# Keep-warm matmuls on TensorE, a reordered token-list tail and a later static weight split

A Trainium2 kernel in raw Bass, reviewed for correctness before it was run.

## The reference

~~~python
import numpy as np
import jax
import jax.numpy as jnp
def _softmax(x, axis=-1):
    return jax.nn.softmax(x, axis=axis)
def _gelu(x):
    return jax.nn.gelu(x, approximate=True)
def _silu(x):
    return jax.nn.silu(x)
def _sigmoid(x):
    return jax.nn.sigmoid(x)
def _layernorm(x, axis=-1, eps=1e-05):
    m = jnp.mean(x, axis=axis, keepdims=True)
    v = jnp.var(x, axis=axis, keepdims=True)
    return (x - m) / jnp.sqrt(v + eps)
def _scatter_add(tgt, idx, src, axis=0):
    return tgt.at[idx].add(src)
def _segment_sum(src, seg, n):
    return jax.ops.segment_sum(src, seg, n)
kernel_name = 'mk_sandwich_d1_jaxref_r4_a9de32'
def setup_inputs(seed: int=0):
    np.random.seed(seed)
    _w = jnp.asarray
    def _L0_attn_setup():
        import jax, jax.numpy as jnp
        import numpy as np
        B, S, D, H = (2, 512, 512, 16)
        HD = D // H
        SCALE = 1.0 / np.sqrt(D).astype(np.float32)
        key = jax.random.key(seed)
        k1, k2, k3 = jax.random.split(key, 3)
        x = jax.random.normal(k1, (B, S, D), dtype=jnp.float32)
        W_qkv = jax.random.normal(k2, (3 * D, D), dtype=jnp.float32) * (1.0 / np.sqrt(D))
        W_proj = jax.random.normal(k3, (D, D), dtype=jnp.float32) * (1.0 / np.sqrt(D))
        return {'x': x, 'W_qkv': W_qkv, 'W_proj': W_proj}
    _L0_attn_in = _L0_attn_setup()
    def _L0_ffn_setup():
        import jax, jax.numpy as jnp
        import numpy as np
        B, S, D = (2, 512, 512)
        MOE_D = 352
        E = 16
        K = 6
        ALPHA = 0.001
        def _moe_forward(x, gate_w, w_gate, w_up, w_down):
            b, s, d = x.shape
            T = b * s
            h = x.reshape(T, d)
            logits = h @ gate_w.T
            scores = jax.nn.softmax(logits.astype(jnp.float32), axis=-1)
            topk_w, topk_idx = jax.lax.top_k(scores, K)
            cw = jnp.zeros((T, E), jnp.float32)
            cw = cw.at[jnp.arange(T)[:, None], topk_idx].add(topk_w)
            y = jnp.zeros((T, d), x.dtype)
            for e in range(E):
                g = h @ w_gate[e].T
                u = h @ w_up[e].T
                out = jax.nn.silu(g) * u @ w_down[e].T
                y = y + cw[:, e:e + 1].astype(x.dtype) * out
            counts = jnp.sum(jax.nn.one_hot(topk_idx.reshape(b, s * K), E, dtype=jnp.float32), axis=1)
            ce = counts * (E / (s * K))
            scores_bse = scores.reshape(b, s, E)
            aux = jnp.mean(jnp.sum(ce * scores_bse.mean(axis=1), axis=1)) * ALPHA
            return (y.reshape(b, s, d), aux)
        key = jax.random.key(seed)
        ks = jax.random.split(key, 5)
        sd = 1.0 / np.sqrt(D)
        sm = 1.0 / np.sqrt(MOE_D)
        return {'x': jax.random.normal(ks[0], (B, S, D), jnp.float32), 'gate_w': jax.random.normal(ks[1], (E, D), jnp.float32) * sd, 'w_gate': jax.random.normal(ks[2], (E, MOE_D, D), jnp.float32) * sd, 'w_up': jax.random.normal(ks[3], (E, MOE_D, D), jnp.float32) * sd, 'w_down': jax.random.normal(ks[4], (E, D, MOE_D), jnp.float32) * sm}
    _L0_ffn_in = _L0_ffn_setup()
    _d = {'L0_attn_x': _L0_attn_in['x'], 'L0_attn_W_qkv': _L0_attn_in['W_qkv'], 'L0_attn_W_proj': _L0_attn_in['W_proj'], 'L0_ffn_gate_w': _L0_ffn_in['gate_w'], 'L0_ffn_w_gate': _L0_ffn_in['w_gate'], 'L0_ffn_w_up': _L0_ffn_in['w_up'], 'L0_ffn_w_down': _L0_ffn_in['w_down']}
    _x0 = _d['L0_attn_x']
    _d['L0_attn_x'] = jax.random.normal(jax.random.fold_in(jax.random.key(seed), 1), (1, 2048, 512), dtype=_x0.dtype)
    del _x0
    return _d
def reference(L0_attn_x, L0_attn_W_qkv, L0_attn_W_proj, L0_ffn_gate_w, L0_ffn_w_gate, L0_ffn_w_up, L0_ffn_w_down):
    def _L0_attn_ref(x, W_qkv, W_proj):
        import jax, jax.numpy as jnp
        import numpy as np
        B, S, D, H = (2, 512, 512, 16)
        HD = D // H
        SCALE = 1.0 / np.sqrt(D).astype(np.float32)
        b, s, d = x.shape
        qkv = x @ W_qkv.T
        q, k, v = jnp.split(qkv, 3, axis=-1)
        q = q.reshape(b, s, H, HD).transpose(0, 2, 1, 3)
        k = k.reshape(b, s, H, HD).transpose(0, 2, 1, 3)
        v = v.reshape(b, s, H, HD).transpose(0, 2, 1, 3)
        attn = jnp.einsum('bhqd,bhkd->bhqk', q, k) * SCALE
        causal = jnp.tril(jnp.ones((s, s), dtype=bool))
        attn = jnp.where(causal[None, None], attn, -jnp.inf)
        probs = jax.nn.softmax(attn, axis=-1)
        out = jnp.einsum('bhqk,bhkd->bhqd', probs, v)
        out = out.transpose(0, 2, 1, 3).reshape(b, s, d)
        return out @ W_proj.T
    def _L0_ffn_ref(x, gate_w, w_gate, w_up, w_down):
        import jax, jax.numpy as jnp
        import numpy as np
        B, S, D = (2, 512, 512)
        MOE_D = 352
        E = 16
        K = 6
        ALPHA = 0.001
        def _moe_forward(x, gate_w, w_gate, w_up, w_down):
            b, s, d = x.shape
            T = b * s
            h = x.reshape(T, d)
            logits = h @ gate_w.T
            scores = jax.nn.softmax(logits.astype(jnp.float32), axis=-1)
            topk_w, topk_idx = jax.lax.top_k(scores, K)
            cw = jnp.zeros((T, E), jnp.float32)
            cw = cw.at[jnp.arange(T)[:, None], topk_idx].add(topk_w)
            y = jnp.zeros((T, d), x.dtype)
            for e in range(E):
                g = h @ w_gate[e].T
                u = h @ w_up[e].T
                out = jax.nn.silu(g) * u @ w_down[e].T
                y = y + cw[:, e:e + 1].astype(x.dtype) * out
            counts = jnp.sum(jax.nn.one_hot(topk_idx.reshape(b, s * K), E, dtype=jnp.float32), axis=1)
            ce = counts * (E / (s * K))
            scores_bse = scores.reshape(b, s, E)
            aux = jnp.mean(jnp.sum(ce * scores_bse.mean(axis=1), axis=1)) * ALPHA
            return (y.reshape(b, s, d), aux)
        y, _aux = _moe_forward(x, gate_w, w_gate, w_up, w_down)
        return y
    x = L0_attn_x
    x = x + _layernorm(_L0_attn_ref(_layernorm(x, axis=-1), L0_attn_W_qkv, L0_attn_W_proj), axis=-1)
    x = x + _layernorm(_L0_ffn_ref(_layernorm(x, axis=-1), L0_ffn_gate_w, L0_ffn_w_gate, L0_ffn_w_up, L0_ffn_w_down), axis=-1)
    return x
_drawn_inputs = setup_inputs
def setup_inputs(seed=0):
    import zlib
    import numpy as np
    out = dict(_drawn_inputs(seed))
    spreads = {}
    factors = {}
    for name, (base, spread) in spreads.items():
        noise = np.random.default_rng([zlib.crc32(name.encode()), seed]).standard_normal(out[name].shape)
        drawn = base * np.exp(spread * noise) if base else spread * noise
        out[name] = jnp.asarray(drawn.astype(out[name].dtype))
    for name, factor in factors.items():
        out[name] = (out[name] * factor).astype(out[name].dtype)
    return out
~~~

## The kernel before

This version passed the check below.

Parts that the change does not touch are left out, as marked.

~~~python
from contextlib import ExitStack
import numpy as np
import concourse.bass as bass
from concourse import mybir
F32 = mybir.dt.float32
F32R = mybir.dt.float32r
ALU = mybir.AluOpType
ACT = mybir.ActivationFunctionType
AX_X = mybir.AxisListType.X
P = 128
T, D, H = 2048, 512, 16
HD = D // H
E, F, TOPK = 16, 352, 6
KC = D // P
NT = T // P
NB = 512
NTB = T // NB
EPS = 1e-5
SCALE = float(1.0 / np.sqrt(D))
MASKED = -1e30
LOWEST = -3e38
VW = 2 * HD + 1
PIECE = 256
VPIECES = D // PIECE
QK_PIECES = 2 * D // PIECE
PIECE_UNITS = PIECE // P * NTB
QK_UNITS = QK_PIECES * PIECE_UNITS
CHUNKS = E * F // P
PAIRS = CHUNKS // 2
SPLITS = 6
GROUP = 32
NGROUPS = E * F // GROUP
GPE = F // GROUP
# ... lines 34 to 56 left out
PIECES = [(qb, kb) for qb in range(NT) for kb in range(qb // 4 + 1)]
NPC = len(PIECES)
QA = 12
NPC_A = sum(1 for qb, _ in PIECES if qb < QA)
K_ROWS, ROW_MAX = 3 * HD, 3 * HD
KQ_LOADS = 6
Q_NEAR = NT // 2
NPC_NEAR = sum(1 for qb, _ in PIECES if qb < Q_NEAR)
QK_ORDER = (2, 0, 3, 1)
MASK_STEPS = 7
QK_LOADS_AT = range(2, 3 + KC)
QK_RING = 4
# ... lines 69 to 80 left out
def head0_turned_at(n):
    return [part for part in "ab" if head0_ready(part) in head0_pieces(n - 1)]
def attention_constants(nc, pool, step, ident, ident_r, mask_q, mask_k, mask_f):
    count = [0]
    def make(ins):
        count[0] += 1
        ins.then_inc(step, 1)
        pool.wait_ge(step, count[0])
    make(nc.gpsimd.tensor_copy(ident_r[:], ident[:]))
    make(nc.gpsimd.memset(mask_f[:], 0.0))
# ... lines 91 to 97 left out
def embed_qkv(nc, ctx, space, x_dram, wqkv_dram, rows, v_all, ident, ln_consts, qk_dram, multi, stack1, early_landed,
              head0_max_landed, parked, masks):
    sb = lambda n, s, d: space.enter_context(nc.sbuf_tensor(n, s, d))
    pb = lambda n, s: space.enter_context(nc.psum_tensor(n, s, F32))
    spent = [place for places in parked for place in places]
    def sem(n):
        spent.append(ctx.enter_context(nc.semaphore(n)))
# ... lines 105 to 183 left out
    def pool_part(pool):
        nc.gpsimd.memset(ident[:], 0.0).then_inc(ident_made, 1)
        pool.wait_ge(ident_made, 1)
        nc.gpsimd.affine_select(out=ident[:], in_=ident[:], compare_op=ALU.not_equal, fill=1.0, base=0,
# ... lines 188 to 215 left out
        for q in range(1, QK_PIECES):
# ... lines 217 to 220 left out
            split(q, slice(0, KC))
        attention_constants(nc, pool, masks_step, ident, mask_f=xn[:, 0, 0:2 * P], **masks)
        for slot in range(2):
            pool.wait_ge(xT_copied[slot], 32 * NT // 2)
# ... lines 225 to 238 left out
    def act_part(act):
# ... lines 240 to 260 left out
        def unit_high(n, k, q, f, tb):
            act.wait_ge(unit_ready, n + 1)
            if n >= QK_RING:
                act.wait_ge(*parked_unit(n - QK_RING))
            nc.scalar.activation(qk_hi[n % QK_RING], qp[:, k, :], ACT.Copy).then_inc(unit_hi_done, 1)
        qk_units(unit_high)
    def dve_part(dve):
# ... lines 268 to 315 left out
        def unit_low(n, k, q, f, tb):
            dve.wait_ge(unit_hi_done, n + 1)
            nc.vector.tensor_tensor(qk_lo[n % QK_RING], qp[:, k, :], f32(qk_hi[n % QK_RING]),
                                    ALU.subtract).then_inc(unit_lo_done, 1)
            for i in head0_pieces(n):
# ... lines 321 to 329 left out
            nc.vector.reduce_max(part_max[:, qb, kb:kb + 1], vp[:, i % 2, 0:k1 - k0], AX_X).then_inc(piece_done, 1)
        def row_maxima(part):
            tiles = slice(0, QA) if part == "a" else slice(QA, NT)
            dve.wait_ge(piece_done, head0_ready(part) + 1)
            nc.vector.tensor_reduce(row_max[:, tiles], part_max[:, tiles, :], AX_X, ALU.max).then_inc(row_max_done, 1)
        def maxima_out(part):
            dst, n = (max_a, QA) if part == "a" else (max_b, NT - QA)
            dve.wait_ge(max_turned, 1 if part == "a" else 2)
            nc.vector.tensor_scalar(dst, tp[0:n, 0, 0, :], -1.0, None, ALU.mult).then_inc(max_out, 1)
        dve.wait_ge(tp_ready, NT)
        nc.vector.memset(part_max, LOWEST).then_inc(maxima_cleared, 1)
        dve.wait_ge(maxima_cleared, 1)
        qk_units(unit_low)
    def pe_part(pe):
        pe.wait_ge(ident_made, 2)
        def transpose_tile(t, k):
            pe.wait_ge(xn_ready, t + 1)
            if inside(t, -2, NT):
                pe.wait_ge(xt_lo_done, t - 1)
            for c in range(KC):
                last = nc.tensor.transpose(tp[:, k % 2, c, :], xn[:, k % 2, c * P:(c + 1) * P], ident[:])
            last.then_inc(tp_ready, 1)
        def values(t, k):
            if inside(t, 1, NT) and not at_first(t):
                transpose_tile(t + 1, k + 1)
            pe.wait_ge(xt_lo_done, t + 1)
            if inside(t, -2, NT):
                pe.wait_ge(v_lo_done, t - 1)
            for v in range(VPIECES):
                if at_first(t):
                    pe.wait_ge(wv_lo_done, v + 1)
                    if v == 1:
                        transpose_tile(1, 1)
                last = three_passes(nc, vp[:, k % 2, v * PIECE:(v + 1) * PIECE],
                                    lambda c: (xt_hi[:, k % 2, c], xt_lo[:, k % 2, c], w_hi[v][:, c], w_lo[v][:, c]), KC)
            last.then_inc(v_ready, 1)
        transpose_tile(0, 0)
        stepped(pe, 4, 2, 4, NT, values)
        def unit(n, k, q, f, tb):
            if n == 0:
                for slot in range(2):
                    pe.wait_ge(xT_copied[slot], 32 * NT // 2)
            pe.wait_ge(wqk_lo_done, KC + q)
            if n >= 2:
                pe.wait_ge(unit_lo_done, n - 1)
            cols, toks = slice(f * P, (f + 1) * P), slice(tb * NB, (tb + 1) * NB)
            pieces = list(head0_pieces(n - 1))
            for c in range(KC):
                last = three_passes(nc, qp[:, k, :],
                                    lambda c: (w_hi[slot_of(q)][:, c, cols], w_lo[slot_of(q)][:, c, cols],
                                               xT_hi[:, c, toks], xT_lo[:, c, toks]), KC, (c,))
                if c == KC - 1:
                    last.then_inc(unit_ready, 1)
# ... lines 383 to 387 left out
        def piece(i):
# ... lines 389 to 395 left out
            diagonal = k1 == (qb + 1) * P
            last = nc.tensor.matmul(vp[:, i % 2, 0:k1 - k0], multi[0:K_ROWS, 1, qb * P:(qb + 1) * P],
                                    multi[0:K_ROWS, 0, k0:k1], start=True, stop=not diagonal)
            if diagonal:
                last = nc.tensor.matmul(vp[:, i % 2, k1 - k0 - P:k1 - k0], masks["ident_r"][:], masks["mask_q"][:],
                                        start=False, stop=True)
            last.then_inc(piece_ready, 1)
        def turn_maxima(part):
# ... lines 404 to 407 left out
            else:
                pe.wait_ge(max_out, 1)
            nc.tensor.transpose(tp[0:hi - lo, 0, 0, :], row_max[:, lo:hi], ident[:]).then_inc(max_turned, 1)
        qk_units(unit)
    return (sync_part, pool_part, act_part, dve_part, pe_part), (unit_ready, unit_lo_done, head0_ones), spent
S_TILES = [(j, kp, 2 * P * max(0, kp - 2 * j)) for j in range(NTB) for kp in range(2 * j + 2)]
NS = len(S_TILES)
J_FIRST = [next(t for t, s in enumerate(S_TILES) if s[0] == j) for j in range(NTB)]
J_LAST = [max(t for t, s in enumerate(S_TILES) if s[0] == j) for j in range(NTB)]
LAG = 4
RING = 5
PIECES_AT = (0, 0, 0, 0, 0, 3, 3, 3, 3, 3, 2, 3, 2, 3, 2, 3, 3, 3, 2, 2)
PIECES_AT_FIRST = (1, 1, 1, 2, 2, 3, 3, 3, 3, 2, 1, 2, 1, 2, 2, 2, 2, 2, 3, 2)
# ... lines 421 to 427 left out
SHARED_AT = {3: "max_b", 6: 3, 9: 0, 15: 1, 16: "max_a", 18: 2}
FW = VW + 1
WHOLE, WHOLE_LAST = {10}, {7, 17, 18}
HI_DVE, HI_DVE_LAST = {2, 3}, {1, 2, 3, 4, 5, 8, 9, 11, 13, 15, 19}
LO_POOL, LO_POOL_LAST = set(range(NS)) - {0, 1, 2, 18, 19} - WHOLE, {0}
# ... lines 433 to 443 left out
def attention(nc, ctx, rows, v_all, ident, qk_dram, multi, stack1, early_landed, head0_max_landed, parked, masks, flat, wproj_dram,
              wgate_dram, wproj_landed, units, spent):
    sb = lambda n, s, d: ctx.enter_context(nc.sbuf_tensor(n, s, d))
    pb = lambda n, s: ctx.enter_context(nc.psum_tensor(n, s, F32))
    sem = lambda n: ctx.enter_context(nc.semaphore(n))
# ... lines 449 to 480 left out
    def heads(eng, head):
        head(0, 0, 0, True, False)
        with eng.Fori(0, (H - 2) // 2) as i:
            head(i * 2 + 1, 1, i, False, False)
            head(i * 2 + 2, 0, i + 1, False, False)
        head(H - 1, 1, (H - 1) // 2, False, True)
    def wait_hi(eng, h, t):
        tiles = hi_dve_tiles(h)
# ... lines 489 to 594 left out
    def dve_part(dve):
# ... lines 596 to 602 left out
        def row_maxima(h, part):
            tiles, count, done = ((slice(0, QA), NPC_A, row_max_a) if part == "a" else
                                  (slice(QA, NT), NPC, row_max_b))
            dve.wait_ge(piece_done, (h - 1) * NPC + count)
            nc.vector.tensor_reduce(row_max[:, tiles], part_max[:, tiles, :], AX_X, ALU.max).then_inc(done, 1)
        def maxima_out(h, part):
# ... lines 609 to 665 left out
    def pe_part(pe):
# ... lines 667 to 715 left out
        def scores(h, p, t):
# ... lines 717 to 719 left out
            for b in range(2):
# ... lines 721 to 726 left out
                if diagonal:
                    mask = mask_k[:, :] if b and not skipped else mask_k[:, P:2 * P]
                    last = nc.tensor.matmul(sp_[:, t % 2, b, first:first + mask.shape[1]], ident_r[:], mask,
                                            start=False, stop=True)
            last.then_inc(scores_ready, 1)
        def head(h, p, visit, first, last):
# ... lines 733 to 795 left out
def embed_attention(nc, x_dram, wqkv_dram, rows, v_all, ident, ln_consts, qk_dram, multi, stack1, early_landed,
                    head0_max_landed, masks, flat, wproj_dram, wgate_dram, wproj_landed):
    with ExitStack() as ctx, ExitStack() as early:
        parked = [[early.enter_context(nc.semaphore(f"qk_parked{q}{i}")) for i in range(QK_RING)] for q in range(3)]
        with ExitStack() as space:
            embed, units, spent = embed_qkv(nc, early, space, x_dram, wqkv_dram, rows, v_all, ident, ln_consts, qk_dram, multi,
                                            stack1, early_landed, head0_max_landed, parked, masks)
        attend, attended = attention(nc, ctx, rows, v_all, ident, qk_dram, multi, stack1, early_landed, head0_max_landed, parked,
                                     masks, flat, wproj_dram, wgate_dram, wproj_landed, units, spent)
    return embed, attend, attended
I32 = mybir.dt.int32
F16 = mybir.dt.float16
SLOTS = T // P
FORCED = 3
STAGED = 2
TILES = (T * TOPK + E * (P - 1)) // P
QUADS = -(-(T * TOPK // P - FORCED - 3 * E) // 4)
DOUBLES = (TILES - 4 * QUADS - E - FORCED) // 2
SINGLES = TILES - 4 * QUADS - 2 * DOUBLES - FORCED
assert SINGLES >= E
KINDS = ((4, 0, QUADS), (2, QUADS, QUADS + DOUBLES), (1, QUADS + DOUBLES, QUADS + DOUBLES + SINGLES))
LISTED = KINDS[-1][2]
BLOCKS = LISTED + FORCED
def spread():
    order = [1] * FORCED
    twice, spare = DOUBLES - QUADS, SINGLES - QUADS
    for g in range(QUADS):
        order += [4, 1] + [2] * (1 + (g < twice)) + [1] * (g < spare)
    assert all(order[FORCED:].count(n) == hi - lo for n, lo, hi in KINDS)
    return order
SIZE = spread()
FIRST = [sum(SIZE[:b]) for b in range(BLOCKS + 1)]
BLOCK_OF = [b for b in range(BLOCKS) for _ in range(SIZE[b])]
ENTRY = [LISTED + b if b < FORCED else
         next(lo for n, lo, hi in KINDS if n == SIZE[b]) + SIZE[FORCED:b].count(SIZE[b]) for b in range(BLOCKS)]
assert FIRST[BLOCKS] == TILES and sorted(ENTRY) == list(range(BLOCKS))
GU = KC * 2 * F
WCOLS = GU + 3 * D
HROW = D + E
STRIDE = SLOTS + 1
NO_SLOT = E * STRIDE
WINDOW = (E - TOPK + 1) * STRIDE
HCH = ((0, 128), (128, 128), (256, 96))
W_PARTS = tuple((c * 2 * F, (c + 1) * 2 * F) for c in range(KC)) + tuple((GU + c * D, GU + (c + 1) * D) for c in range(3))
GU_PARTS = KC
NP = len(W_PARTS)
CODE_BIT = 65536
KIND_AT = 32
JUST_UNDER = -(1.0 - 1e-5)
BATCHES = ((0, 4), (4, 8), (8, 12), (12, 16))
BATCH_OF = [b for b, (lo, hi) in enumerate(BATCHES) for _ in range(lo, hi)]
LOGITS_IN = tuple(hi + 2 for _, hi in BATCHES)
HOT_RING = 4
EDGES_POOL = (10, 13)
EDGE_ITEMS = [(s, k) for s in range(NT) if s not in EDGES_POOL for k in range(TOPK)]
LANE_ITEMS = [(s, k) for s in range(NT) for k in range(TOPK)]
EDGES_AT = {9: 6, 10: 6, 11: 6, 12: 6, 13: 6, 14: 5, 15: 6}
LANES_AT = {9: (3, 6), 10: (3, 6), 11: (3, 0), 12: (0, 5), 13: (3, 6), 14: (3, 4), 15: (3, 3)}
LISTS_AT = {10: 0, 11: 1, 12: 2, 13: 3, 14: 4, 15: 5}
LAST_PAIRS = ([(12, k) for k in range(TOPK)] + [(13, k) for k in range(3)] + [(14, k) for k in range(4)] + [(13, 3), (14, 4), (14, 5), (15, 0),
              (13, 4), (15, 1), (15, 2), (15, 3), (13, 5), (15, 4), (15, 5)])
LIST_ORDER = (0, 1, 2, 3, 4, 5, 6, 7, 8, 10, 9, 11, 12, 14, 13, 15)
FORCED_COLS = (FORCED - 1) * STRIDE + 1
SPLIT_AT = {3: (0, 1), 4: (2, 3), 5: (4, 5), 6: (6,)}
ZERO_AT = 5
GROUPS = ((0, 2), (2, 4), (4, 8), (8, 12), (12, 16))
STATS_ACT = (2, 4, 8, 12)
def by_dve(g):
    return [t for t in range(*GROUPS[g]) if t not in STATS_ACT]
def moments_before(g):
    return 2 * sum(len(by_dve(i)) for i in range(g))
LAST_LOADS = ((0, 1), (1, 2), (2, 3), (3, 4)) + tuple((t, t + 2) for t in range(4, NT - 2, 2)) + ((NT - 2, NT - 1), (NT - 1, NT))
LAST_LOAD_OF = [q for q, (lo, hi) in enumerate(LAST_LOADS) for _ in range(lo, hi)]
ID_RING, AHEAD = 12, 4
def split_plan():
    front, back = [{t: [] for t in range(TILES)} for _ in range(2)]
    for b in range(STAGED, BLOCKS):
        f, n, after_one = FIRST[b - 1], SIZE[b - 1], SIZE[b - 2] == 1
        for i in range(NP):
            if b == STAGED:
                back[f].append((b, i))
            elif b == FORCED:
                back[f + (i >= GU_PARTS)].append((b, i))
            elif n == 1:
                (front[f] if 2 <= i < GU_PARTS else back[f + (1 if i >= GU_PARTS else -1)]).append((b, i))
            elif i < GU_PARTS:
                back[f + (after_one and i >= (2 if n == 2 else 1))].append((b, i))
            else:
                back[f + 1 + (after_one and n == 4)].append((b, i))
    return front, back
FRONT_SPLITS, BACK_SPLITS = split_plan()
assert ([q for t in range(TILES) for q in FRONT_SPLITS[t] + BACK_SPLITS[t]] ==
        [(b, i) for b in range(STAGED, BLOCKS) for i in range(NP)])
def shared_space(ctx, nc, big, parts):
    with ExitStack() as inner:
        small = [inner.enter_context(nc.sbuf_tensor(*part)) for part in parts]
    return small, [ctx.enter_context(nc.sbuf_tensor(*one)) for one in big]
def layer_stage(nc, embed, attend, attended, x_dram, wproj_landed, w_dram, h_dram, acc_dram, list_dram, chosen_dram, out_dram, rows, flat, ident, ln_consts):
    with ExitStack() as ctx:
        sb = lambda n, s, d: ctx.enter_context(nc.sbuf_tensor(n, s, d))
        pb = lambda n, s: ctx.enter_context(nc.psum_tensor(n, s, F32))
        sem = lambda n: ctx.enter_context(nc.semaphore(n))
# ... lines 898 to 943 left out
        rstd, veps, minus, act_sum, act_square = (sb(f"m_{n}", [P, NT, 1], F32) for n in ("rstd", "veps", "minus", "act_sum", "act_square"))
        at_ps2 = pb("p_at_ps", [P, 2, NB])
        ht_ps = pb("p_ht_ps", [P, NB])
        prj = pb("p_prj", [P, 2, NB])
        logit_ps = pb("p_logit_ps", [P, NB])
        rank_ps = pb("p_rank_ps", [P, NB])
        list_ps = pb("p_list_ps", [P, NB])
        at_ps, gp, up = at_ps2[:, 0, :], prj[:, 0, :], prj[:, 1, :]
        yp = (at_ps2[:, 1, :], logit_ps[:, :])
        p_w_hi_done, p_w_lo_done = sem("p_w_hi_done"), sem("p_w_lo_done")
        x_landed = [sem(f"p_x_landed{i}") for i in range(4)]
# ... lines 955 to 970 left out
        CONSTANTS = 23 + FORCED
        TABLES = 32
# ... lines 973 to 1000 left out
        def wait_slot(eng, s):
            if s >= HOT_RING:
                eng.wait_ge(listed, LIST_ORDER.index(s - HOT_RING) + 1)
        def row_id(t):
            b = BLOCK_OF[t]
# ... lines 1006 to 1021 left out
        def _(sp):
# ... lines 1023 to 1029 left out
            for t in range(LOGITS_IN[-1] + 3):
# ... lines 1031 to 1037 left out
                if t == ZERO_AT:
# ... lines 1039 to 1041 left out
                    sp.dma_start(h_dram[T:T + P, :], zeros[:]).then_inc(cleared, 16)
                    sp.wait_ge(wexp_lo_done, NP)
                    sp.dma_start(w_raw[0][:], w_dram[1]).then_inc(wexp_landed, 16)
                for b, (lo, hi) in enumerate(BATCHES):
# ... lines 1046 to 1075 left out
            sp.dma_start(chosen[:, 0:LISTED, :], chosen_dram.unsqueeze(0).to_broadcast([P, LISTED, E])).then_inc(chosen_landed, 16)
            sp.wait_ge(wexp_lo_done, 2 * NP)
            load_down(3, load_gate_up(3))
            for b in range(STAGED, BLOCKS):
# ... lines 1080 to 1085 left out
                if b + 2 < BLOCKS:
                    sp.wait_ge(w_lo_done, splits_before(b) + GU_PARTS)
                    e = load_gate_up(b + 2)
                    sp.wait_ge(w_lo_done, splits_before(b) + NP)
                    load_down(b + 2, e)
            for t in range(TILES - 4, TILES):
# ... lines 1092 to 1101 left out
        def _(pool):
            def constant(shape, **kw):
                nc.gpsimd.iota(shape, channel_multiplier=kw.pop("channel_multiplier", 0),
                               allow_small_or_imprecise_dtypes=True, **kw).then_inc(made, 1)
            embed[1](pool)
            last_output = attend[1](pool)
# ... lines 1108 to 1214 left out
        def _(act):
# ... lines 1216 to 1233 left out
            edged = [0]
            def edges(count):
                for s, k in EDGE_ITEMS[edged[0]:edged[0] + count]:
                    if k == 0:
# ... lines 1238 to 1336 left out
            def split(b, i):
                a, z = W_PARTS[i]
                act.wait_ge((gu_landed if i < GU_PARTS else down_landed)[b % 2], raw_landed(b))
                act.wait_ge(u_ready if i < GU_PARTS else y_ready, FIRST[b - 1])
                nc.scalar.activation(w_hi[b % 2][:, a:z], raw_of(b)[:, a:z], ACT.Copy).then_inc(w_hi_done, 1)
            high_part(0)
# ... lines 1343 to 1372 left out
        def _(dve):
# ... lines 1374 to 1378 left out
            def weight_low(c, lo, raw, hi):
                dve.wait_ge(p_w_hi_done, c + 1)
                nc.vector.tensor_tensor(lo, raw, f32(hi), ALU.subtract).then_inc(p_w_lo_done, 1)
            def static_low(b, i):
                a, z = W_PARTS[i]
                dve.wait_ge(wexp_hi_done, b * NP + i + 1)
                nc.vector.tensor_tensor(w_lo[b][:, a:z], w_raw[0][:, a:z], f32(w_hi[b][:, a:z]),
                                        ALU.subtract).then_inc(wexp_lo_done, 1)
# ... lines 1387 to 1448 left out
            laned = [0]
            def lanes(count):
                for s, k in LANE_ITEMS[laned[0]:laned[0] + count]:
                    if k == 0:
# ... lines 1453 to 1478 left out
            for t in range(NT):
# ... lines 1480 to 1492 left out
                for i in SPLIT_AT.get(t, ()):
                    static_low(0, i)
                for b in range(len(BATCHES)):
                    if t == LOGITS_IN[b] + 1 and t + 1 < NT:
# ... lines 1497 to 1577 left out
                                        f32(at_hi[:, t % 2]).rearrange("p c q -> p (c q)"),
                                        ALU.subtract).then_inc(at_lo_done, 1)
            def times_gate(t):
                dve.wait_ge(gate_done, t + 1)
                dve.wait_ge(u_ready, t + 1)
                if t >= 2:
                    dve.wait_ge(at_ready, t - 1)
                nc.vector.tensor_tensor(act_f[:, t % 2, :], up[:, 0:F], gate[:, t % 2, :], ALU.mult).then_inc(act_done, 1)
            def low(b, i):
                a, z = W_PARTS[i]
                dve.wait_ge(w_hi_done, splits_before(b) + i + 1)
                nc.vector.tensor_tensor(w_lo[b % 2][:, a:z], raw_of(b)[:, a:z], f32(w_hi[b % 2][:, a:z]),
                                        ALU.subtract).then_inc(w_lo_done, 1)
            nc.vector.memset(at_ps[:, 2 * P:3 * P], 0.0).then_inc(hidden_cleared, 1)
            low_part(0)
            for i in range(NP):
                static_low(1, i)
            for t in range(TILES):
                for b, i in FRONT_SPLITS[t]:
                    low(b, i)
                if t:
                    hidden_low(t - 1)
                if t + 1 < TILES:
                    low_part(t + 1)
                for b, i in BACK_SPLITS[t][:1]:
                    if SIZE[BLOCK_OF[t]] > 1:
                        low(b, i)
                times_gate(t)
                for b, i in BACK_SPLITS[t][1 if SIZE[BLOCK_OF[t]] > 1 else 0:]:
                    low(b, i)
            hidden_low(TILES - 1)
            def statistics(g):
                tiles, before = by_dve(g), moments_before(g)
                for t in tiles:
                    dve.wait_ge(sum_landed[LAST_LOAD_OF[t]], 16)
                    nc.vector.bn_stats(st[:, t], final_tile(t)).then_inc(stats, 1)
                for i, t in enumerate(tiles):
                    dve.wait_ge(stats, before + i + 1)
                    nc.vector.bn_aggr(mv[:, t], st[:, t]).then_inc(stats, 1)
            statistics(0)
            for g, (lo, hi) in enumerate(GROUPS):
# ... lines 1619 to 1621 left out
                for t in range(lo, hi):
                    dve.wait_ge(centred, t + 1)
                    nc.vector.scalar_tensor_tensor(rows[:, t, :], final_tile(t), rstd[:, t, 0:1], rows[:, t, :],
                                                   ALU.mult, ALU.add).then_inc(out_ready, 1)
        @block.tensor
        def _(pe):
            embed[4](pe)
            last_values, last_turn = attend[4](pe)
            def turn_attention(t):
# ... lines 1631 to 1636 left out
                for c in range(KC):
                    last = nc.tensor.transpose(at_ps2[:, t % 2, c * P:(c + 1) * P], rows[:, t, c * P:(c + 1) * P], ident[:])
                last.then_inc(p_at_ready, 1)
            def project(t):
# ... lines 1641 to 1649 left out
                last.then_inc(proj_ready, 1)
            def turn_normal(s):
                pe.wait_ge(hn_ready, s + 1)
                if s:
                    pe.wait_ge(p_ht_copied, s)
                for c in range(KC):
                    last = nc.tensor.transpose(ht_ps[:, c * P:(c + 1) * P], hn[:, s % 4, c * P:(c + 1) * P], ident[:])
                last.then_inc(p_ht_ready, 1)
            def router_logits(s):
# ... lines 1659 to 1663 left out
                for c in range(KC):
                    last = nc.tensor.matmul(logit_ps[0:E, at:at + P], w_gate[:, c, :], ht[:, s % 2, c], start=c == 0, stop=c == KC - 1)
                last.then_inc(logits_ready, 1)
            def turn_logits(b):
# ... lines 1668 to 1671 left out
                for i in range(hi - lo):
                    last = nc.tensor.transpose(rank_ps[:, P + i * E:P + (i + 1) * E], turned_in[:, i * P:(i + 1) * P],
                                               ident[0:E, 0:E])
                last.then_inc(logits_turned, 1)
            def rank(b):
# ... lines 1677 to 1683 left out
                spread = rank_ps[:, 0:n * E].rearrange("p (t e) -> p t e", t=n)
                nc.tensor.matmul(spread, ones16[:], earlier[:, b:b + 1, :].to_broadcast([P, n, E]), start=True,
                                 stop=False, skip_group_check=True)
                for s in range(n - 1):
                    nc.tensor.matmul(spread[:, s + 1:n], ones16[:], mask[:, lo + s:lo + s + 1, :].to_broadcast([P, n - 1 - s, E]),
                                     start=False, stop=False, skip_group_check=True)
                nc.tensor.matmul(spread, before16[:], mask[:, lo:hi, :], start=False, stop=True,
                                 skip_group_check=True).then_inc(rank_ready, 1)
            def list_tokens(s):
                pe.wait_ge(lane_done, TOPK * (s + 1))
                if s in EDGES_POOL:
                    pe.wait_ge(edge_pool, TOPK * (EDGES_POOL.index(s) + 1))
                else:
                    pe.wait_ge(edge_act, EDGE_ITEMS.index((s, TOPK - 1)) + 1)
                if s == 0:
                    nc.tensor.matmul(list_ps[:, 0:NO_SLOT], zero16[:], edge_iota[:], start=True, stop=False, skip_group_check=True)
                for k in range(TOPK):
                    last = nc.tensor.matmul(list_ps[:, window(k)], lane_hot[:, s % HOT_RING, k, :],
                                            edge_hot[:, s % HOT_RING, k, :], start=False, stop=False, skip_group_check=True)
                last.then_inc(listed, 1)
            def list_last_pairs():
                for n, (s, k) in enumerate(LAST_PAIRS):
                    pe.wait_ge(lane_done, TOPK * s + k + 1)
                    if s in EDGES_POOL:
                        pe.wait_ge(edge_pool, TOPK * EDGES_POOL.index(s) + k + 1)
                    else:
                        pe.wait_ge(edge_act, EDGE_ITEMS.index((s, k)) + 1)
                    last = nc.tensor.matmul(list_ps[:, window(k)], lane_hot[:, s % HOT_RING, k, :],
                                            edge_hot[:, s % HOT_RING, k, :], start=False, stop=n == len(LAST_PAIRS) - 1,
                                            skip_group_check=True)
                    if k == TOPK - 1:
                        last.then_inc(listed, 1)
            turn_attention(0)
            last_values()
            for t in range(NT):
                if t + 1 < NT:
# ... lines 1720 to 1722 left out
                        turn_logits(b)
                project(t)
                if t == 0:
                    last_turn()
                for b in range(len(BATCHES)):
                    if t == LOGITS_IN[b] + 2:
                        rank(b)
                if t >= 2:
                    turn_normal(t - 2)
                if t >= 3:
                    router_logits(t - 3)
                if t in LISTS_AT:
                    list_tokens(LISTS_AT[t])
            rank(2)
            router_logits(NT - 3)
            turn_normal(NT - 2)
            list_tokens(6)
            router_logits(NT - 2)
            list_tokens(7)
            turn_normal(NT - 1)
            router_logits(NT - 1)
            turn_logits(3)
            list_tokens(8)
            rank(3)
            list_tokens(10)
            pe.wait_ge(code_ready, len(BATCHES))
            pe.wait_ge(earlier_ready, len(BATCHES))
            nc.tensor.matmul(rank_ps[:, 0:E], ones16[:], earlier[:, len(BATCHES), :], start=True, stop=True).then_inc(counted, 1)
            list_tokens(9)
            list_tokens(11)
            list_last_pairs()
            def turn_rows(t):
                pe.wait_ge(h_landed[t % 4], 16 * (t // 4 + 1))
                pe.wait_ge(p_ht_copied, NT)
                if t:
                    pe.wait_ge(ht_lo_done, t)
                for c in range(KC):
                    last = nc.tensor.transpose(ht_ps[:, c * P:(c + 1) * P], gathered[:, t % 4, c * P:(c + 1) * P], ident[:])
                last.then_inc(ht_ready, 1)
            def hidden(t, m, bank, ready):
                w, b = BLOCK_OF[t] % 2, BLOCK_OF[t]
                if t == 0 and bank is gp:
                    for part in range(2):
                        if part:
                            pe.wait_ge(ht_lo_done, 1)
                        for c in range(KC):
# ... lines 1769 to 1771 left out
                            for parts in ((ht_lo, w_hi),) if part else ((ht_hi, w_hi), (ht_hi, w_lo)):
                                last = nc.tensor.matmul(bank[:, 0:F], parts[0][:, 0, c], parts[1][w][:, cols],
                                                        start=part == c == 0 and parts[1] is w_hi, stop=part == 1 and c == KC - 1)
                    last.then_inc(ready, 1)
                    return
                for c in range(KC):
                    if first_in_block(t) and bank is gp:
                        if b < STAGED:
                            pe.wait_ge(wexp_lo_done, b * NP + c + 1)
                        else:
                            pe.wait_ge(w_lo_done, splits_before(b) + c + 1)
# ... lines 1783 to 1786 left out
            def turn_hidden(t):
# ... lines 1788 to 1792 left out
                for c, (f0, n) in enumerate(HCH):
                    last = nc.tensor.transpose(at_ps[0:n, c * P:(c + 1) * P], act_f[:, t % 2, f0:f0 + n], ident[:])
                last.then_inc(at_ready, 1)
            def down(t):
                w = BLOCK_OF[t] % 2
                pe.wait_ge(at_lo_done, t + 1)
                if t >= 2:
                    pe.wait_ge(y_done, t - 1)
                if first_in_block(t):
                    b = BLOCK_OF[t]
                    if b < STAGED:
                        pe.wait_ge(wexp_lo_done, (b + 1) * NP)
                    else:
                        pe.wait_ge(w_lo_done, splits_before(b) + NP)
                def pairs(c):
                    n, cols = HCH[c][1], slice(GU + c * D, GU + (c + 1) * D)
                    return at_hi[0:n, t % 2, c], at_lo[0:n, t % 2, c], w_hi[w][0:n, cols], w_lo[w][0:n, cols]
                three_passes(nc, yp[t % 2], pairs, 3).then_inc(y_ready, 1)
            turn_rows(0)
            for t in range(TILES):
                if t:
                    pe.wait_ge(ht_lo_done, t + 1)
                    pe.wait_ge(gate_done, t)
                else:
                    pe.wait_ge(ht_hi_done, 1)
                hidden(t, 0, gp, g_ready)
                if t:
                    turn_hidden(t - 1)
                if t + 1 < TILES:
                    turn_rows(t + 1)
                hidden(t, 1, up, u_ready)
                if t:
                    down(t - 1)
            turn_hidden(TILES - 1)
            down(TILES - 1)
def build_layer(nc, x, wqkv, wproj, wgate, wexp, out):
    qk_dram = nc.dram_tensor("qk_parts", [4, D, T], F32, kind="Internal").ap()
    h_dram = nc.dram_tensor("h_rows", [T + P, HROW], F32, kind="Internal").ap()
    acc_dram = nc.dram_tensor("acc_rows", [T + P, D], F32, kind="Internal").ap()
    chosen_dram = nc.dram_tensor("chosen_rows", [LISTED, E], F32, kind="Internal").ap()
    list_dram = nc.dram_tensor("list_rows", [P, NO_SLOT + 4], I32, kind="Internal").ap()
    x_tiles = x.rearrange("(n p) d -> n p d", p=P)
    out_tiles = out.rearrange("(n p) d -> n p d", p=P)
    with ExitStack() as ctx:
        rows = ctx.enter_context(nc.sbuf_tensor("rows", [P, NT, D], F32))
        ident = ctx.enter_context(nc.sbuf_tensor("ident", [P, P], F32))
        ln_consts = ctx.enter_context(nc.sbuf_tensor("ln_consts", [P, 2], F32))
        with nc.sbuf_tensor("multi", [P, 2, T], F32R) as multi:
            pass
        flat = ctx.enter_context(nc.sbuf_tensor("multi_raw", [P, 2 * T], F32))
        early_landed = [ctx.enter_context(nc.semaphore(f"early_landed{p}")) for p in range(2)]
        head0_max_landed = ctx.enter_context(nc.semaphore("head0_max_landed"))
        wproj_landed = ctx.enter_context(nc.semaphore("wproj_landed"))
        with ExitStack() as early:
            v_all = early.enter_context(nc.sbuf_tensor("v_all", [P, H, NT, VW], F32R))
            masks = {n: early.enter_context(nc.sbuf_tensor(n, shape, dtype)) for n, shape, dtype in (
# ... lines 1849 to 1852 left out
            stack1 = [early.enter_context(nc.sbuf_tensor(n, [P, T], F32R)) for n in ("k_stack1", "q_stack1")]
            embed, attend, attended = embed_attention(nc, x_tiles, wqkv, rows, v_all, ident, ln_consts, qk_dram, multi, stack1,
                                                      early_landed, head0_max_landed, masks, flat, wproj, wgate, wproj_landed)
        layer_stage(nc, embed, attend, attended, x_tiles, wproj_landed, wexp, h_dram, acc_dram, list_dram, chosen_dram, out_tiles, rows, flat, ident, ln_consts)
def kernel(L0_attn_x, L0_attn_W_qkv, L0_attn_W_proj, L0_ffn_gate_w, L0_ffn_w_gate, L0_ffn_w_up, L0_ffn_w_down):
    import concourse.bacc as bacc
# ... lines 1859 to 1875 left out
    aps = {n: nc.dram_tensor(n, a.shape, mybir.dt.from_np(a.dtype), kind="ExternalInput").ap() for n, a in arrays.items()}
    out = nc.dram_tensor("out", (T, D), F32, kind="ExternalOutput").ap()
# ... lines 1878 to 1881 left out
~~~

## The change

The change keeps TensorE's clock warm through waits at the start of the embedding stage and around the router and expert stage. It does so by issuing throwaway identity matmuls into PSUM banks that hold no live result. It also lists token tile 9 before tile 10, turns the last normalised tile one step earlier, and updates `LIST_ORDER` to match. On VectorE, the low parts of block 1's down weights move behind `low_part(1)`, so that the first tile's work starts sooner.

~~~diff
--- before.py
+++ after.py
@@ -341,8 +341,11 @@
         dve.wait_ge(maxima_cleared, 1)
         qk_units(unit_low)
     def pe_part(pe):
         pe.wait_ge(ident_made, 2)
+        def stay_awake(count):
+            for _ in range(count):
+                nc.tensor.matmul(qp[:, 0, 0:P], ident[:], ident[:], start=True, stop=True)
         def transpose_tile(t, k):
             pe.wait_ge(xn_ready, t + 1)
             if inside(t, -2, NT):
                 pe.wait_ge(xt_lo_done, t - 1)
@@ -358,13 +361,16 @@
             for v in range(VPIECES):
                 if at_first(t):
                     pe.wait_ge(wv_lo_done, v + 1)
                     if v == 1:
+                        stay_awake(4)
                         transpose_tile(1, 1)
                 last = three_passes(nc, vp[:, k % 2, v * PIECE:(v + 1) * PIECE],
                                     lambda c: (xt_hi[:, k % 2, c], xt_lo[:, k % 2, c], w_hi[v][:, c], w_lo[v][:, c]), KC)
             last.then_inc(v_ready, 1)
+        stay_awake(10)
         transpose_tile(0, 0)
+        stay_awake(5)
         stepped(pe, 4, 2, 4, NT, values)
         def unit(n, k, q, f, tb):
             if n == 0:
                 for slot in range(2):
@@ -853,9 +859,9 @@
 LANES_AT = {9: (3, 6), 10: (3, 6), 11: (3, 0), 12: (0, 5), 13: (3, 6), 14: (3, 4), 15: (3, 3)}
 LISTS_AT = {10: 0, 11: 1, 12: 2, 13: 3, 14: 4, 15: 5}
 LAST_PAIRS = ([(12, k) for k in range(TOPK)] + [(13, k) for k in range(3)] + [(14, k) for k in range(4)] + [(13, 3), (14, 4), (14, 5), (15, 0),
               (13, 4), (15, 1), (15, 2), (15, 3), (13, 5), (15, 4), (15, 5)])
-LIST_ORDER = (0, 1, 2, 3, 4, 5, 6, 7, 8, 10, 9, 11, 12, 14, 13, 15)
+LIST_ORDER = (0, 1, 2, 3, 4, 5, 6, 7, 8, 9, 10, 11, 12, 14, 13, 15)
 FORCED_COLS = (FORCED - 1) * STRIDE + 1
 SPLIT_AT = {3: (0, 1), 4: (2, 3), 5: (4, 5), 6: (6,)}
 ZERO_AT = 5
 GROUPS = ((0, 2), (2, 4), (4, 8), (8, 12), (12, 16))
@@ -1589,17 +1595,20 @@
                 nc.vector.tensor_tensor(w_lo[b % 2][:, a:z], raw_of(b)[:, a:z], f32(w_hi[b % 2][:, a:z]),
                                         ALU.subtract).then_inc(w_lo_done, 1)
             nc.vector.memset(at_ps[:, 2 * P:3 * P], 0.0).then_inc(hidden_cleared, 1)
             low_part(0)
-            for i in range(NP):
+            for i in range(GU_PARTS):
                 static_low(1, i)
             for t in range(TILES):
                 for b, i in FRONT_SPLITS[t]:
                     low(b, i)
                 if t:
                     hidden_low(t - 1)
                 if t + 1 < TILES:
                     low_part(t + 1)
+                if t == 0:
+                    for i in range(GU_PARTS, NP):
+                        static_low(1, i)
                 for b, i in BACK_SPLITS[t][:1]:
                     if SIZE[BLOCK_OF[t]] > 1:
                         low(b, i)
                 times_gate(t)
@@ -1700,8 +1709,11 @@
                 for k in range(TOPK):
                     last = nc.tensor.matmul(list_ps[:, window(k)], lane_hot[:, s % HOT_RING, k, :],
                                             edge_hot[:, s % HOT_RING, k, :], start=False, stop=False, skip_group_check=True)
                 last.then_inc(listed, 1)
+            def stay_awake(count):
+                for _ in range(count):
+                    nc.tensor.matmul(at_ps2[:, 0, 0:P], ident[:], ident[:], start=True, stop=True)
             def list_last_pairs():
                 for n, (s, k) in enumerate(LAST_PAIRS):
                     pe.wait_ge(lane_done, TOPK * s + k + 1)
                     if s in EDGES_POOL:
@@ -1734,22 +1746,24 @@
                 if t in LISTS_AT:
                     list_tokens(LISTS_AT[t])
             rank(2)
             router_logits(NT - 3)
+            stay_awake(9)
             turn_normal(NT - 2)
             list_tokens(6)
             router_logits(NT - 2)
+            turn_normal(NT - 1)
             list_tokens(7)
-            turn_normal(NT - 1)
             router_logits(NT - 1)
             turn_logits(3)
             list_tokens(8)
+            stay_awake(6)
             rank(3)
-            list_tokens(10)
+            list_tokens(9)
             pe.wait_ge(code_ready, len(BATCHES))
             pe.wait_ge(earlier_ready, len(BATCHES))
             nc.tensor.matmul(rank_ps[:, 0:E], ones16[:], earlier[:, len(BATCHES), :], start=True, stop=True).then_inc(counted, 1)
-            list_tokens(9)
+            list_tokens(10)
             list_tokens(11)
             list_last_pairs()
             def turn_rows(t):
                 pe.wait_ge(h_landed[t % 4], 16 * (t // 4 + 1))
@@ -1807,9 +1821,11 @@
                 def pairs(c):
                     n, cols = HCH[c][1], slice(GU + c * D, GU + (c + 1) * D)
                     return at_hi[0:n, t % 2, c], at_lo[0:n, t % 2, c], w_hi[w][0:n, cols], w_lo[w][0:n, cols]
                 three_passes(nc, yp[t % 2], pairs, 3).then_inc(y_ready, 1)
+            stay_awake(13)
             turn_rows(0)
+            stay_awake(2)
             for t in range(TILES):
                 if t:
                     pe.wait_ge(ht_lo_done, t + 1)
                     pe.wait_ge(gate_done, t)
~~~

## The check

The check is the build for the chip, then a run in the instruction-level simulator with its race detector on. The run must end, and the outputs must be finite and agree with the reference within bounds. The ways it can end:

A. it passes
B. a data race: two accesses to the same memory (SBUF, PSUM or DRAM) that nothing orders, a PSUM bank conflict among them
C. a semaphore race: a wait that different increments can meet, or an increment or clear that is not ordered with a wait and can change what the wait sees
D. deadlock or hang: instructions wait on each other for ever, whether the build finds the cycle, the simulator stops, or the run times out
E. NaN or inf turns up in an output or on the way
F. wrong values: finite, but they differ from the reference by more than the check allows
G. a read of memory that was never written or still holds another tile's data, or an access out of bounds
H. the build refuses the kernel: no space, an operand or instruction that the hardware rules do not allow, or a check of the builder such as low-precision accumulation
I. the chip stops the program with an error

## The review, before the run

**Embedding `stay_awake` (safe).** It runs after `pe.wait_ge(ident_made, 2)`, so `ident` is complete. It writes `qp[:, 0, 0:P]`, whose readers shown are ScalarE and VectorE in the QK units. ScalarE waits on `unit_ready`, which later TensorE matmuls increment, and VectorE on `unit_hi_done`, which ScalarE increments. Unit 0 reopens the bank on the same in-order engine. No accumulation group is open in `qp` at any of the three calls.

**`LIST_ORDER` (safe).** TensorE now lists 0 to 11 in order. `LAST_PAIRS` then completes 12, 14, 13, 15, which matches the new tuple. `wait_slot` for tile 13 now needs 10 listings and for tile 14 needs 11. Listing 9 now precedes the `counted` matmul, so it needs `edge_act` for tile 9 first. Those edges depend on batch 2's rank and on listing 5, both earlier. A cycle would need tile 9's edges to wait, directly or through another engine, on listing 9 or something TensorE issues after it, such as `counted`, which is unlikely, though that code is not shown.

**`turn_normal(NT - 1)` earlier (safe).** It waits for `hn_ready` 16 and `p_ht_copied` 15. Neither should need listing 7, whose slot serves tile 11.

**Split `static_low(1, …)` (safe).** Gate/up parts 0–3 still precede tile 1's `wexp_lo_done` waits of 8 to 11. Parts 4–6 follow `low_part(1)`, which needs nothing from TensorE later than `turn_rows(1)`. TensorE reaches that without the down parts. `down(1)` waits for `2 * NP` = 14, and so does SP before it loads block 3. ScalarE's split for block 3 waits for `u_ready`/`y_ready` of 2. The count stays in order.

**Layer `stay_awake`, first two calls.** They write `at_ps2[:, 0, 0:P]`. `turn_attention(14)` last filled that bank, and its readers should be finished, since `project(14)` needs both split halves. Calls (9) and (6) come before later `listed` and `rank_ready` increments. VectorE's subsequent lane and rank work waits on those.

**Layer `stay_awake(13)` and `(2)` (least trusted).** `at_ps` is `at_ps2[:, 0, :]`, the same bank. VectorE also writes it: `nc.vector.memset(at_ps[:, 2 * P:3 * P], 0.0).then_inc(hidden_cleared, 1)`. The memset clears what the 96-row third hidden transpose leaves unwritten.

- Memset before the matmuls? TensorE's last waits before `stay_awake(13)` are those in `list_last_pairs`: `lane_done`, `edge_pool` and `edge_act`. VectorE's lanes come before the memset in its program, so `lane_done` 96 does not cover it. No wait on `hidden_cleared` is added before the new calls. The natural place for the existing wait is `turn_hidden(0)`, one trip later.
- Matmuls before the memset? TensorE's last `listed` increment precedes `stay_awake(13)`. Its next increment is `ht_ready` from `turn_rows(0)`, which feeds `low_part(0)`, after the memset.

So neither side is ordered. The columns differ (0–127 against 256–383), so no value is damaged byte for byte. However, all 512 fp32 columns form one bank on the same partitions. The Trainium skill's PSUM page says two engines on one bank and quadrant collide even at disjoint columns, and that guarding must be by bank.

The times also lie close. The 13 matmuls start as soon as the last listing is issued and fill the wait for gathered rows. VectorE may reach its memset in that same interval, before it blocks in `low_part(0)`. `stay_awake(2)` follows the wait on `h_landed`, but nothing shown puts the memset in that chain.

The old version had no such overlap: between `turn_attention(14)` and `turn_hidden(0)` TensorE left this bank alone. A wait on `hidden_cleared` before `stay_awake(13)`, or another idle bank, would close it.

**Numerics and build.** Throwaway results are never read. fp32 `ident` operands and a 128-column output are legal. Clearing written-bits does not erase the memset's zeros, and the later transposes already did the same.

The remaining doubt is whether the detector works by bank or by byte.

Chances: A 0.24, B 0.66, C 0.01, D 0.04, E 0.01, F 0.02, G 0.01, H 0.01, I 0.00.
Forecast: B

## The result

The version failed with a data race.

~~~text
PsumBankConflict: PSUM bank conflict (core 0): DVE WRITE(p_at_ps) and the earlier PE WRITE(p_at_ps) both use PSUM bank 0, partitions 0-31, and nothing orders them: the earlier instruction is PE instruction #4727 and engine DVE is only synchronized with PE instructions through #4708. Two engines may not access one 2048-byte PSUM bank within the same 32-partition quadrant at the same time, reads included and whether or not their bytes overlap (here partitions 0-127 on PE and 0-127 on DVE): the bank is one single-ported RAM per partition and the hardware does not arbitrate. On trn2 the NEFF runs to completion and NRT reports TRAINIUM_NC_ERROR_TYPE_PSUM_COLLISION (NRT_EXEC_COMPLETED_WITH_ERR, code 1004), a colliding read can return corrupted data and a colliding Activation or DVE write is mostly dropped; measured for every pairing of a PE write, an Activation read or write and a DVE read or write in one block, clean across quadrants and across banks. Order the two with a semaphore wait, or put them on different banks. (neuron-cc's scheduler fences such pairs, in a pass concourse does not run; Tile serializes the accesses to each PSUM bank.)
Prior Instruction I-15611 :  PE Matmult out=[dt.float32@p_at_ps_set:[[1024, 128], [1, 128]]] in=[dt.float32@ident_set:[[128, 128], [1, 128]], dt.float32@ident_set:[[128, 128], [1, 128]]] start_tensor_calc=True stop_tensor_calc=True tile_size=(128, 128) tile_position=(0, 0) 
Current Instruction I-9752 : DVE Memset wait:S[p_tables]>=32 out=[dt.float32@p_at_ps_set+256:[[1024, 128], [1, 128]]] mode=Const constant=0  update:S[m_hidden_cleared]++1
~~~

## The repair

A later version passed the same check. Against the failing version:

~~~diff
--- before.py
+++ after.py
@@ -1706,19 +1706,19 @@
                     pe.wait_ge(edge_act, EDGE_ITEMS.index((s, TOPK - 1)) + 1)
                 if s == 0:
                     nc.tensor.matmul(list_ps[:, 0:NO_SLOT], zero16[:], edge_iota[:], start=True, stop=False, skip_group_check=True)
                 for k in range(TOPK):
                     last = nc.tensor.matmul(list_ps[:, window(k)], lane_hot[:, s % HOT_RING, k, :],
                                             edge_hot[:, s % HOT_RING, k, :], start=False, stop=False, skip_group_check=True)
                 last.then_inc(listed, 1)
             def stay_awake(count):
                 for _ in range(count):
-                    nc.tensor.matmul(at_ps2[:, 0, 0:P], ident[:], ident[:], start=True, stop=True)
+                    nc.tensor.matmul(at_ps2[:, 1, 0:P], ident[:], ident[:], start=True, stop=True)
             def list_last_pairs():
                 for n, (s, k) in enumerate(LAST_PAIRS):
                     pe.wait_ge(lane_done, TOPK * s + k + 1)
                     if s in EDGES_POOL:
                         pe.wait_ge(edge_pool, TOPK * EDGES_POOL.index(s) + k + 1)
                     else:
                         pe.wait_ge(edge_act, EDGE_ITEMS.index((s, k)) + 1)
                     last = nc.tensor.matmul(list_ps[:, window(k)], lane_hot[:, s % HOT_RING, k, :],
                                             edge_hot[:, s % HOT_RING, k, :], start=False, stop=n == len(LAST_PAIRS) - 1,
~~~

## Why

**The fault.** The layer stage's new helper writes the first 128 columns of one PSUM bank:

`nc.tensor.matmul(at_ps2[:, 0, 0:P], ident[:], ident[:], start=True, stop=True)`

The name `at_ps` is that same bank, from `at_ps, gp, up = at_ps2[:, 0, :], prj[:, 0, :], prj[:, 1, :]`. VectorE writes it too:

`nc.vector.memset(at_ps[:, 2 * P:3 * P], 0.0).then_inc(hidden_cleared, 1)`

The columns are 0–127 and 256–383, which the tool prints as `p_at_ps_set` and `p_at_ps_set+256`. No byte is shared, but both accesses span 128 partitions of one 2048-byte bank, so an order is still needed.

**Why nothing orders them.** The printed memset waits only on `S[p_tables]>=32`. According to the tool, everything VectorE has waited for covers TensorE only through #4708. The conflicting matmul is #4727.

The gap of 19 fits the code. After the last matmul of `list_last_pairs` come `stay_awake(13)`, the four transposes of `turn_rows(0)` and `stay_awake(2)`, and 13 + 4 + 2 = 19. If each matmul and transpose takes one number and waits take none, #4708 is the last listing matmul. #4727 is then the second filler of `stay_awake(2)`, and the 13 earlier fillers lie beyond the ordered prefix as well.

TensorE's only increment in that stretch is `ht_ready`, and VectorE calls `low_part(0)` only after the memset. In the other direction, the new calls add no wait on `hidden_cleared`. Neither write therefore waits for the other. The old version used this bank on TensorE in the attention transposes and next in `turn_hidden(0)`. With no filler between those, it passed.

**The repair.** One line changes: the helper now writes `at_ps2[:, 1, 0:P]`. With `NB` = 512 fp32, index 1 is the next 2 KiB bank, so this helper's fillers no longer share a bank with the memset.

The new bank is idle over all four calls. Its last contents are the transposes of `turn_attention(15)`, since t % 2 selects the bank. They feed `project(15)`, whose waits are in lines left out and which TensorE issues before the first of these calls. Its next use is `yp[0]`, the output of `down(0)`, which comes after `stay_awake(2)` on the same in-order engine and starts its own group. The fillers' values are never read.

The repair is a cure. It removes the shared bank, and the repaired version passed.

**Lines with nothing to do with it.** The repaired version keeps the embedding stage's fillers in `qp`, the new `LIST_ORDER`, the moved `turn_normal(NT - 1)` and listings, and the split `static_low` loop. All passed with it.

**Not settled.** The instruction numbering is not printed, so which filler is #4727 is a fit to the count. The chain behind `p_tables` is in lines left out. A wait on `hidden_cleared` before `stay_awake(13)` would also order the pair, but it could stall the engine that the fillers are meant to keep busy, and it was not run.

## On a chip

Yes, if the two writes overlap in time, which nothing shown measures: the Trainium skill's PSUM page and the tool message both give error 1004 for such a pair even at disjoint columns, with the VectorE write mostly dropped. By the code, a dropped memset would leave stale data in rows 96–127 of the third block, and `down` reads only `0:n` with n = 96 there, so the error status is the surer harm.

## The review in hindsight

The review forecast B and named the pair the tool printed. The deciding step was resolving the alias, "`at_ps` is `at_ps2[:, 0, :]`, the same bank", and then testing the order both ways. It found no wait on `hidden_cleared` before the fillers, and `ht_ready` as TensorE's next increment, which feeds `low_part(0)`, after the memset in VectorE's program. It then applied the bank rule to columns 0–127 and 256–383 and did not clear the pair as disjoint. It also proposed another idle bank, which is the repair that passed.

Its doubt, "whether the detector works by bank or by byte", was answered by the message: by bank, "whether or not their bytes overlap". The review treated `stay_awake(13)` as the likelier half. The count of 19 instructions fits a filler of `stay_awake(2)`, which the review had kept under suspicion with "nothing shown puts the memset in that chain". No other step needs correcting.

## What to carry to other kernels

A throwaway matmul is a real PSUM write. Before choosing its target, list every other access to that 2 KiB bank under all its alias names, including one-off memsets. Order them by bank and quadrant, because disjoint columns do not separate two engines. Check the order both ways: what the filler's engine has waited for, and the last instruction of that engine which the other one has waited for. A good candidate to check is a bank whose last read TensorE has already waited for, whose next use comes later on TensorE, and in which no accumulation group is open.
